# A change to a kernel

A Trainium2 kernel in raw Bass. Each change is traced through the code before it is run; then its result is given, and at the end why.

## The inputs

From the reference program:

~~~python
kernel_name = 'mk_adaln_attn_ffn_d1_seqx_r8_ee9bc7'
~~~

The reference program's inputs, by name, type and shape:

~~~text
x: float32 [8, 128, 512]
condB_codebook: float32 [8]
itok_B_0_7: int32 [8]
L0_cond_weight: float32 [512, 512]
L0_cond_scale_log: float32 [512, 4, 1]
L0_cond_lora_A: float32 [64, 512]
L0_cond_lora_B: float32 [512, 64]
L0_attn_Wqkv: float32 [512, 384]
L0_attn_bqkv: float32 [384]
L0_attn_Wo: float32 [128, 512]
L0_attn_bo: float32 [512]
L0_cond2_W: float32 [512, 512]
L0_cond2_Wr: float32 [8, 512]
L0_cond2_A: float32 [8, 16, 512]
L0_cond2_B: float32 [8, 512, 16]
L0_ffn_qweight: int32 [512, 512]
L0_ffn_scale: float32 []
L0_ffn_zero_point: float32 []
L0_ffn_bias: float32 [512]
~~~

## The kernel

This version passes the check below. Parts that the changes do not touch are left out, as marked.

~~~python
from contextlib import ExitStack
import concourse.bass as bass
from concourse import mybir
F32 = mybir.dt.float32
F32R = mybir.dt.float32r
I32 = mybir.dt.int32
U32 = mybir.dt.uint32
ALU = mybir.AluOpType
ACT = mybir.ActivationFunctionType
AX = mybir.AxisListType
P = 128
def block_kernel(nc, small_in, lora_in, hl_t, x_t, cond_w, q_t, moe_w, wo_t, exp_b, wqkv, ffn_bias, lang, out):
    BATCH, SEQ, C = out.shape
    CT = C // P
    HALVES = 2
    TPH = BATCH // HALVES
    HT = TPH * SEQ
    PAIRS = BATCH // 2
    PT = 2 * SEQ
    D = wo_t.shape[2]
    RANK = P // 2
    E, R = 8, 16
    ER = E * R
    HL = hl_t.shape[2]
    LEVELS = 8
    CUTS = LEVELS - 1
    GROUPS = CT * CT
    SOFTMAX_SCALE = float(D) ** -0.5
    LORA_SCALE = 32.0 / 64.0
    CUT_GAIN = 2.0 ** 40
    LANG_BIAS = 5.0
    EXPERT_SCALE = 32.0 / 16.0
    CODEBOOK_FLOOR = 1e-8
    WARM_UP = 26
    X_LOADS = ("x0", "x0", "x1", "x1", "x2", "x2", "x2", "x2")
    HL_PARTS = ((0, 1), (2, 3), (4,), (5, 6, 7))
    assert SEQ == P and D == P and ER == P and HL == ER + E and HT == 512 and C == 512
    assert x_t.shape == (PAIRS, P, CT, PT)
    with ExitStack() as ctx:
        def sb(name, shape, dt=F32):
            return ctx.enter_context(nc.sbuf_tensor(name, shape, dt))
        def sem(name):
            return ctx.enter_context(nc.semaphore(name))
        SMALL = small_in.shape[1]
# ... lines 45 to 53 left out
        levels = sb("levels", [P, LEVELS])
        cuts = sb("cuts", [P, CUTS])
        cut_bias = sb("cut_bias", [P, CUTS])
        ident = sb("ident", [P, P])
        ident_r = sb("ident_r", [P, P], F32R)
        lora = sb("lora", [P, 2, C])
        hlT = sb("hlT", [P, CT, HL])
        xT = sb("xT", [P, PAIRS, CT, PT])
        xT_hi = sb("xT_hi", [P, CT, BATCH * SEQ], F32R)
        xT_lo = sb("xT_lo", [P, CT, BATCH * SEQ], F32R)
        lora_hi, lora_lo = xT_lo[0:RANK, 0:2, HT:HT + C], xT_lo[0:RANK, 2:4, HT:HT + C]
        cond_n = sb("cond_n", [P, CT, C])
        q_i = sb("q_i", [P, CT, C], I32)
        moe = sb("moe", [P, CT, C])
        wqkv_n = sb("wqkv_n", [P, CT, 3 * D])
        split_a_hi = sb("split_a_hi", [P, CT, C], F32R)
        split_a_lo = sb("split_a_lo", [P, CT, C], F32R)
        split_b_hi = sb("split_b_hi", [P, CT, C], F32R)
        split_b_lo = sb("split_b_lo", [P, CT, C], F32R)
        G_hi = sb("G_hi", [P, CT, C], F32R)
        G_lo = sb("G_lo", [P, CT, C], F32R)
        wqkv_hi = sb("wqkv_hi", [P, CT, 3 * D], F32R)
        wqkv_lo = sb("wqkv_lo", [P, CT, 3 * D], F32R)
        expb = sb("expb", [P, CT, ER])
        woT = sb("woT", [P, CT, D])
        def as_tiles(ap):
            return ap.rearrange("p (t n) -> p t n", t=CT)
        woT_hi = as_tiles(sb("woT_hi", [P, C], F32R)[:, :])
        woT_lo = as_tiles(sb("woT_lo", [P, C], F32R)[:, :])
        ones = sb("ones", [P, P])
        ones_r = sb("ones_r", [P, P], F32R)
        bo_G = sb("bo_G", [P, C])
        bo_G_hi = sb("bo_G_hi", [P, C], F32R)
        bo_G_lo = sb("bo_G_lo", [P, C], F32R)
        bo_HL = sb("bo_HL", [P, HL])
        Bf_hi = sb("Bf_hi", [P, C], F32R)
        Bf_lo = sb("Bf_lo", [P, C], F32R)
        woG_hi = sb("woG_hi", [P, C], F32R)[:, :]
        woG_lo = sb("woG_lo", [P, C], F32R)[:, :]
        woHL = sb("woHL", [D, HL])
        boG = sb("boG", [P, C])
        y_bias = ffn_bias_bc
        hl_bias = sb("hl_bias", [P, HL])
        delta = sb("delta", [P, CT, C])
        cond_work = sb("cond_work", [P, 2, CT, C])
        level = cond_work[:, 0, :, :]
        beyond = [cond_work[:, 1, 2 * n:2 * n + 2, :].rearrange("p t n -> p (t n)") for n in range(2)]
        beyond.append(lora[:, :, :].rearrange("p a n -> p (a n)"))
        w_ffn = q_i[:, :, :].bitcast(F32)
        def place(ap, n):
            return ap[:, 2 * n:2 * n + 2, :]
        qT, kT = place(cond_n, 0), place(cond_n, 1)
        vT, v = place(delta, 0), place(delta, 1)
        probs, probsT = place(moe, 0), place(moe, 1)
        oT, gh = place(q_i, 0).bitcast(F32), place(q_i, 1).bitcast(F32)
        oT_hi, ghT_hi = place(split_a_hi, 0), place(split_a_hi, 1)
        oT_lo, ghT_lo = place(split_a_lo, 0), place(split_a_lo, 1)
        neg_max = sb("neg_max", [P, BATCH])
        row_sum = sb("row_sum", [P, BATCH])
# ... lines 113 to 123 left out
        EARLY = 7
        psum = [ctx.enter_context(nc.psum_tensor(f"psum{b}", [P, 512], F32)) for b in range(8)]
        LOADS = (["small", "lora_b", "lora_a", "hlT", "x0", "x1", "x2", "woT", "exp_b", "wqkv", "ffn_bias", "lang"]
                 + [f"{n}{o}" for n in ("q", "moe") for o in range(CT)] + ["cond_w0", "cond_w1"])
        loaded = {n: sem(f"ld_{n}") for n in LOADS}
        delta_done = sem("delta_done")
        G_done = sem("G_done")
        Bf_done = sem("Bf_done")
        woG_done = sem("woG_done")
        woHL_done = sem("woHL_done")
        boG_done = sem("boG_done")
        boHL_done = sem("boHL_done")
        xhl_done = sem("xhl_done")
        M_done = sem("M_done")
        qkvT_done = sem("qkvT_done")
        v_done = sem("v_done")
        scores_done = sem("scores_done")
        probsT_done = sem("probsT_done")
        oT_done = sem("oT_done")
        hl_done = sem("hl_done")
        ghT_done = sem("ghT_done")
        y_done = sem("y_done")
        lora_hi_ready = sem("lora_hi_ready")
        scale_ready = sem("scale_ready")
        level_set = sem("level_set")
        delta_ready = sem("delta_ready")
        beyond_ready = sem("beyond_ready")
        Bf_hi_ready = sem("Bf_hi_ready")
        woG_hi_ready = sem("woG_hi_ready")
        woT_hi_ready = sem("woT_hi_ready")
        xT_hi_ready = sem("xT_hi_ready")
        G_hi_ready = sem("G_hi_ready")
        hl_raw_ready = sem("hl_raw_ready")
        woHL_ready = sem("woHL_ready")
        boG_ready = sem("boG_ready")
        hl_bias_ready = sem("hl_bias_ready")
        wqkv_hi_ready = sem("wqkv_hi_ready")
        w_eff_hi_ready = sem("w_eff_hi_ready")
        M_hi_ready = sem("M_hi_ready")
        qkvT_ready = sem("qkvT_ready")
        v_ready = sem("v_ready")
        exp_ready = sem("exp_ready")
        probsT_ready = sem("probsT_ready")
        oT_ready = sem("oT_ready")
        oT_hi_ready = sem("oT_hi_ready")
        top_exp_ready = sem("top_exp_ready")
        ghT_hi_ready = sem("ghT_hi_ready")
        dve_step = sem("dve_step")
        lora_lo_ready = sem("lora_lo_ready")
        levels_ready = sem("levels_ready")
        picks_ready = sem("picks_ready")
        cut_bias_ready = sem("cut_bias_ready")
        w_ready = sem("w_ready")
        ident_r_ready = sem("ident_r_ready")
        norm_first_ready = sem("norm_first_ready")
        picked = sem("picked")
        G_lo_ready = sem("G_lo_ready")
        Bf_lo_ready = sem("Bf_lo_ready")
        woG_lo_ready = sem("woG_lo_ready")
        lang_hot_ready = sem("lang_hot_ready")
        inv_scale_ready = sem("inv_scale_ready")
        wd_ready = sem("wd_ready")
        w_eff_ready = sem("w_eff_ready")
        w_eff_lo_ready = sem("w_eff_lo_ready")
        bo_G_ready = sem("bo_G_ready")
        bo_HL_ready = sem("bo_HL_ready")
        M_lo_ready = sem("M_lo_ready")
        max_ready = sem("max_ready")
        probs_ready = sem("probs_ready")
        oT_lo_ready = sem("oT_lo_ready")
        logits_ready = sem("logits_ready")
        hl_read = sem("hl_read")
        top_diff_ready = sem("top_diff_ready")
        gh_ready = sem("gh_ready")
        ghT_lo_ready = sem("ghT_lo_ready")
        y_ready = sem("y_ready")
        pool_step = sem("pool_step")
        ident_ready = sem("ident_ready")
        ones_ready = sem("ones_ready")
        y_bias_ready = sem("y_bias_ready")
        norm_late_ready = sem("norm_late_ready")
        level_late_set = sem("level_late_set")
        xT_lo_ready = sem("xT_lo_ready")
        woT_lo_ready = sem("woT_lo_ready")
        wqkv_ready = sem("wqkv_ready")
        hl_x_ready = sem("hl_x_ready")
        stored = sem("stored")
        block = ctx.enter_context(nc.Block())
        @block.sync
        def _(sp):
            def load(name, dst, src):
                sp.dma_start(dst, src).then_inc(loaded[name], 16)
            def load_proj_weights(o):
                load(f"q{o}", q_i[:, o, :], q_t[:, o, :])
                load(f"moe{o}", moe[:, o, :], moe_w[:, o, :])
            load("lora_b", lora[0:RANK, 0, :], lora_in[0:RANK, 0, :])
            load("small", small[:, :], small_in)
            load("cond_w0", cond_n[:, 0:2, :], cond_w[:, 0:2, :])
            load("hlT", hlT[:, :, :], hl_t)
            load("x0", xT[:, 0, :, :], x_t[0])
# ... lines 224 to 228 left out
            load("x1", xT[:, 1, :, :], x_t[1])
            load("woT", woT[:, :, :], wo_t)
            load("exp_b", expb[:, :, :], exp_b)
            load("wqkv", wqkv_n[:, :, :], wqkv)
            load("x2", xT[:, 2:4, :, :].rearrange("p h t n -> p h (t n)"), x_t[2:4].rearrange("h p t n -> p h (t n)"))
# ... lines 234 to 244 left out
        def g_block(ap, g):
            return ap[:, g // CT, (g % CT) * P:(g % CT + 1) * P]
        def x_pair(pair):
            return slice(pair * PT, (pair + 1) * PT)
        def half(ap, h):
            return ap[:, 2 * h:2 * h + 2, :].rearrange("p t n -> p (t n)")
        def blocks(h):
            return cond_n[:, 2 * h:2 * h + 2, :].rearrange("p t (g n) -> p (t g) n", n=P)
        def nth(j, h):
            return CUTS * h + j
        @block.scalar
        def _(act):
            def rounded(hi, full, ready):
                act.activation(hi, full, ACT.Copy).then_inc(ready, 1)
            act.dma_start(lora[0:RANK, 1, :], lora_in[0:RANK, 1, :]).then_inc(loaded["lora_a"], 16)
            for n, name in enumerate(("lora_b", "lora_a")):
                act.wait_ge(loaded[name], 16)
                rounded(lora_hi[:, n, :], lora[0:RANK, n, :], lora_hi_ready)
            act.wait_ge(loaded["small"], 16)
            act.activation(scale, scale, ACT.Exp).then_inc(scale_ready, 1)
            def set_level():
                act.wait_ge(ones_ready, 1)
                act.wait_ge(levels_ready, 1)
                act.activation(half(level, 0), ones[:, 0:1].to_broadcast([P, 2 * C]), ACT.Identity,
                               bias=levels[:, 0:1], scale=0.0).then_inc(level_set, 1)
            def beyond_cut(j, h):
                n = nth(j, h)
                if (j, h) == (0, 0):
                    act.wait_ge(norm_first_ready, 1)
                    act.wait_ge(cut_bias_ready, 1)
                elif j == 0:
                    act.wait_ge(norm_late_ready, 1)
                if n >= len(beyond):
                    act.wait_ge(picked, n - len(beyond) + 1)
                act.activation(beyond[n % len(beyond)], half(cond_n, h), ACT.Relu, bias=cut_bias[:, j:j + 1], scale=CUT_GAIN)\
                   .then_inc(beyond_ready, 1)
            def x_hi(pair):
                act.wait_ge(loaded[X_LOADS[2 * pair]], 16)
                act.wait_ge(loaded[X_LOADS[2 * pair + 1]], 16)
                rounded(xT_hi[:, :, x_pair(pair)], xT[:, pair, :, :], xT_hi_ready)
            def hl_raw(part, bank, at=0):
                ts = HL_PARTS[part]
                act.wait_ge(xhl_done, part + 1)
                act.activation(hl[:, ts[0]:ts[-1] + 1, :],
                               psum[bank][:, at:at + len(ts) * HL].rearrange("p (t n) -> p t n", t=len(ts)),
                               ACT.Copy).then_inc(hl_raw_ready, 1)
            def delta_out(o):
                act.wait_ge(delta_done, o + 1)
                act.activation(delta[:, o, :], psum[o][:, :], ACT.Copy, scale=LORA_SCALE).then_inc(delta_ready, 1)
            def w_eff_hi(o):
                act.wait_ge(w_eff_ready, o + 1)
                rounded(split_a_hi[:, o, :], level[:, o, :], w_eff_hi_ready)
            def wqkv_round(o):
                act.wait_ge(loaded["wqkv"], 16)
                rounded(wqkv_hi[:, o, :], wqkv_n[:, o, :], wqkv_hi_ready)
            set_level()
            for o in range(CT):
                delta_out(o)
            beyond_cut(0, 0)
            beyond_cut(1, 0)
            beyond_cut(2, 0)
            hl_raw(0, 4)
            beyond_cut(3, 0)
            x_hi(0)
            beyond_cut(4, 0)
            beyond_cut(5, 0)
            beyond_cut(6, 0)
            act.wait_ge(loaded["woT"], 16)
            rounded(woT_hi, woT[:, :, :], woT_hi_ready)
            beyond_cut(0, 1)
            wqkv_round(0)
            beyond_cut(1, 1)
            w_eff_hi(0)
            w_eff_hi(1)
            wqkv_round(1)
            wqkv_round(2)
            beyond_cut(2, 1)
            for i in range(CT):
                act.wait_ge(G_done, i + 1)
                rounded(G_hi[:, i, :], psum[i][:, :], G_hi_ready)
            hl_raw(1, 5)
            wqkv_round(3)
            beyond_cut(3, 1)
            x_hi(1)
            act.wait_ge(Bf_done, 1)
            act.activation(Bf_hi[:, :], psum[4][:, :], ACT.Copy, scale=EXPERT_SCALE).then_inc(Bf_hi_ready, 1)
            act.wait_ge(woHL_done, 1)
            act.wait_ge(xhl_done, 3)
            act.activation(woHL[:, :], psum[6][:, 0:HL], ACT.Copy).then_inc(woHL_ready, 1)
            hl_raw(2, 6, HL)
            beyond_cut(4, 1)
            beyond_cut(5, 1)
            act.wait_ge(woG_done, 1)
            rounded(woG_hi, psum[0][:, :], woG_hi_ready)
            beyond_cut(6, 1)
            w_eff_hi(2)
            w_eff_hi(3)
            x_hi(2)
            x_hi(3)
            for i in range(CT):
                act.wait_ge(M_done, i + 1)
                act.activation(split_b_hi[:, i, 0:3 * D], psum[i][:, 0:3 * D], ACT.Copy).then_inc(M_hi_ready, 1)
            def qkv_out(h, which, bank, n):
                act.wait_ge(qkvT_done, n)
                if which == 2:
                    act.activation(vT[:, h, :], psum[bank][:, :], ACT.Copy).then_inc(qkvT_ready, 1)
                else:
                    act.activation((qT, kT)[which][:, h, :], psum[bank][:, :], ACT.Identity,
                                   bias=qkv_bias[:, which:which + 1]).then_inc(qkvT_ready, 1)
            def v_out(h, bank):
                act.wait_ge(v_done, h + 1)
                act.activation(v[:, h, :], psum[bank][:, :], ACT.Copy).then_inc(v_ready, 1)
            def exps(h, bank):
                act.wait_ge(max_ready, h + 1)
                for b in range(TPH):
                    n = TPH * h + b
                    act.activation(probs[:, h, b * P:(b + 1) * P], psum[bank][:, b * P:(b + 1) * P], ACT.Exp,
                                   bias=neg_max[:, n:n + 1], scale=SOFTMAX_SCALE,
                                   accum_out=row_sum[:, n:n + 1]).then_inc(exp_ready, 1)
            def probsT_out(h, bank):
                act.wait_ge(probsT_done, h + 1)
                act.activation(probsT[:, h, :], psum[bank][:, :], ACT.Copy).then_inc(probsT_ready, 1)
            def oT_out(h, bank):
                act.wait_ge(oT_done, h + 1)
                act.activation(oT[:, h, :], psum[bank][:, :], ACT.Identity, bias=qkv_bias[:, 2:3])\
                   .then_inc(oT_ready, 1)
                act.wait_ge(oT_ready, h + 1)
                act.activation(oT_hi[:, h, :], oT[:, h, :], ACT.Copy).then_inc(oT_hi_ready, 1)
            def top_exps(h):
                act.wait_ge(top_diff_ready, h + 1)
                act.activation(top_exp[:, TPH * h:TPH * (h + 1)], top_exp[:, TPH * h:TPH * (h + 1)], ACT.Exp)\
                   .then_inc(top_exp_ready, 1)
            def ghT_out(h, bank):
                act.wait_ge(ghT_done, h + 1)
                act.activation(ghT_hi[:, h, :], psum[bank][:, :], ACT.Copy).then_inc(ghT_hi_ready, 1)
# ... lines 380 to 396 left out
            v_out(1, 2)
            hl_raw(3, 3)
            probsT_out(1, 0)
            oT_out(1, 1)
# ... lines 401 to 403 left out
        def _(pool):
            steps = [0]
            def alone(ins):
                steps[0] += 1
                ins.then_inc(pool_step, 1)
                pool.wait_ge(pool_step, steps[0])
            def rest(lo, full, hi, ready):
                pool.tensor_tensor(lo, full, hi, ALU.subtract).then_inc(ready, 1)
            alone(pool.memset(ident[:, :], 0.0))
            pool.affine_select(out=ident[:, :], in_=ident[:, :], compare_op=ALU.not_equal, fill=1.0,
                               base=0, pattern=[[-1, P]], channel_multiplier=1).then_inc(ident_ready, 1)
            pool.memset(ones[:, :], 1.0).then_inc(ones_ready, 1)
            for e in range(E):
                pool.memset(expert_no[:, e:e + 1], float(e)).then_inc(ident_ready, 1)
            def x_lo(pair):
                pool.wait_ge(xT_hi_ready, pair + 1)
                rest(xT_lo[:, :, x_pair(pair)], xT[:, pair, :, :], xT_hi[:, :, x_pair(pair)], xT_lo_ready)
            def wqkv_rest(o):
                pool.wait_ge(wqkv_hi_ready, o + 1)
                rest(wqkv_lo[:, o, :], wqkv_n[:, o, :], wqkv_hi[:, o, :], wqkv_ready)
            pool.wait_ge(wd_ready, 2)
            pool.wait_ge(inv_scale_ready, 1)
            pool.wait_ge(picked, 2)
            pool.tensor_tensor(blocks(1), blocks(1), inv_scale[:, GROUPS // 2:GROUPS].unsqueeze(2).to_broadcast(
                [P, GROUPS // 2, P]), ALU.mult).then_inc(norm_late_ready, 1)
            pool.wait_ge(picked, 4)
            pool.tensor_copy(half(level, 1), levels[:, 0:1].to_broadcast([P, 2 * C])).then_inc(level_late_set, 1)
            pool.wait_ge(picked, 5)
            x_lo(0)
            pool.wait_ge(woT_hi_ready, 1)
            pool.wait_ge(w_eff_ready, 2)
            rest(woT_lo, woT[:, :, :], woT_hi, woT_lo_ready)
            pool.wait_ge(picked, CUTS + 1)
            wqkv_rest(0)
            pool.wait_ge(G_hi_ready, 1)
            wqkv_rest(1)
            wqkv_rest(2)
            pool.wait_ge(w_eff_lo_ready, 2)
            wqkv_rest(3)
            pool.wait_ge(picked, CUTS + 3)
            x_lo(1)
            x_lo(2)
            x_lo(3)
            def hl_x(part):
                ts = HL_PARTS[part]
                t = slice(ts[0], ts[-1] + 1)
                pool.wait_ge(hl_raw_ready, part + 1)
                pool.wait_ge(hl_bias_ready, 1)
                alone(pool.tensor_tensor(hl[:, t, :], hl[:, t, :],
                                         hl_bias[:, :].unsqueeze(1).to_broadcast([P, len(ts), HL]), ALU.add))
                pool.wait_ge(lang_hot_ready, 1)
                pool.tensor_tensor(hl[:, t, ER:HL], hl[:, t, ER:HL], lang_hot[:, t, :], ALU.add)\
                    .then_inc(hl_x_ready, 1)
            hl_x(0)
            hl_x(1)
            hl_x(2)
            pool.wait_ge(boG_ready, 1)
            pool.wait_ge(loaded["ffn_bias"], 16)
            pool.tensor_tensor(y_bias[:, :], boG[:, :], ffn_bias_bc[:, :], ALU.add).then_inc(y_bias_ready, 1)
            hl_x(3)
        @block.vector
        def _(dve):
            steps = [0]
            def mark(ins):
                steps[0] += 1
                ins.then_inc(dve_step, 1)
                return steps[0]
            def alone(ins):
                dve.wait_ge(dve_step, mark(ins))
            def lora_rest(n):
                dve.wait_ge(lora_hi_ready, n + 1)
                dve.tensor_tensor(lora_lo[:, n, :], lora[0:RANK, n, :], lora_hi[:, n, :], ALU.subtract)\
                   .then_inc(lora_lo_ready, 1)
            dve.wait_ge(loaded["small"], 16)
            mark(dve.tensor_reduce(cb_tmp[:, 0:1], cb, AX.X, ALU.max))
            alone(dve.tensor_reduce(cb_tmp[:, 1:2], cb, AX.X, ALU.min))
# ... lines 480 to 484 left out
            dve.wait_ge(levels_ready, 1)
            alone(dve.tensor_tensor(cuts[:, :], levels[:, 1:LEVELS], levels[:, 0:CUTS], ALU.add))
            cuts_at = mark(dve.tensor_scalar(cuts[:, :], cuts[:, :], 0.5, None, ALU.mult))
            lora_rest(0)
# ... lines 489 to 491 left out
            def bo_hl():
                dve.wait_ge(loaded["hlT"], 16)
                at = mark(dve.tensor_scalar(bo_HL[:, :], hlT[:, 0, :], bo_col[:, 0:1], None, ALU.mult))
                for c in range(1, CT):
                    dve.wait_ge(dve_step, at)
                    ins = dve.scalar_tensor_tensor(bo_HL[:, :], hlT[:, c, :], bo_col[:, c:c + 1], bo_HL[:, :],
                                                   ALU.mult, ALU.add)
                    if c == CT - 1:
                        ins.then_inc(bo_HL_ready, 1)
                    else:
                        at = mark(ins)
            def keep(j, op, k):
                return mark(dve.tensor_tensor(cuts[:, j:j + 1], cuts[:, j:j + 1], cuts[:, k:k + 1], op))
            def w_full(o):
                dve.wait_ge(loaded[f"q{o}"], 16)
                dve.tensor_scalar(w_ffn[:, o, :], q_i[:, o, :], zero_point, ffn_scal, ALU.subtract, ALU.mult)\
                   .then_inc(w_ready, 1)
            def w_delta(h):
                t = slice(2 * h, 2 * h + 2)
                dve.wait_ge(loaded[f"cond_w{h}"], 16)
                dve.wait_ge(delta_ready, 2 * (h + 1))
                dve.tensor_tensor(cond_n[:, t, :], cond_n[:, t, :], delta[:, t, :], ALU.add).then_inc(wd_ready, 1)
            def pick(j, h):
                n = nth(j, h)
                dve.wait_ge(beyond_ready, n + 1)
                if n == 0:
                    dve.wait_ge(picks_ready, 1)
                    dve.wait_ge(level_set, 1)
                elif j == 0:
                    dve.wait_ge(level_late_set, 1)
                else:
                    dve.wait_ge(picked, n)
                dve.copy_predicated(half(level, h), beyond[n % len(beyond)].bitcast(I32),
                                    psum[EARLY][:, j + 1:j + 2].to_broadcast([P, 2 * C])).then_inc(picked, 1)
            def w_eff(o):
                dve.wait_ge(picked, nth(CUTS - 1, o // 2) + 1)
                for g in range(CT * o, CT * (o + 1)):
                    ins = dve.scalar_tensor_tensor(g_block(level, g), g_block(level, g), scale[:, g:g + 1],
                                                   g_block(delta, g), ALU.mult, ALU.add)
                ins.then_inc(w_eff_ready, 1)
            def w_eff_lo(o):
                dve.wait_ge(w_eff_hi_ready, o + 1)
                dve.tensor_tensor(split_a_lo[:, o, :], level[:, o, :], split_a_hi[:, o, :], ALU.subtract)\
                   .then_inc(w_eff_lo_ready, 1)
            def G_rest(i):
                dve.wait_ge(G_hi_ready, i + 1)
                dve.tensor_tensor(G_lo[:, i, :], psum[i][:, :], G_hi[:, i, :], ALU.subtract).then_inc(G_lo_ready, 1)
            dve.wait_ge(dve_step, cuts_at)
            keep(1, ALU.min, 3)
# ... lines 541 to 547 left out
            keep(4, ALU.min, 5)
            kept = keep(6, ALU.max, 5)
            dve.wait_ge(dve_step, kept)
            alone(dve.tensor_tensor(cuts[:, 2:3], cuts[:, 2:3], cuts[:, 3:4], ALU.min))
            dve.tensor_scalar(cut_bias[:, :], cuts[:, :], -CUT_GAIN, None, ALU.mult).then_inc(cut_bias_ready, 1)
            w_delta(0)
            dve.wait_ge(wd_ready, 1)
            dve.wait_ge(inv_scale_ready, 1)
            dve.tensor_tensor(blocks(0), blocks(0), inv_scale[:, 0:GROUPS // 2].unsqueeze(2).to_broadcast(
                [P, GROUPS // 2, P]), ALU.mult).then_inc(norm_first_ready, 1)
            w_full(0)
            bo_hl()
            pick(0, 0)
            w_full(1)
            pick(1, 0)
            w_delta(1)
            pick(2, 0)
            pick(3, 0)
            w_full(2)
            pick(4, 0)
            w_full(3)
            pick(5, 0)
            pick(6, 0)
            w_eff(0)
            w_eff(1)
            pick(0, 1)
            pick(1, 1)
            for i in range(CT):
                G_rest(i)
            w_eff_lo(0)
            w_eff_lo(1)
            pick(2, 1)
            pick(3, 1)
            dve.wait_ge(Bf_hi_ready, 1)
            dve.scalar_tensor_tensor(Bf_lo[:, :], psum[4][:, :], EXPERT_SCALE, Bf_hi[:, :], ALU.mult, ALU.subtract)\
               .then_inc(Bf_lo_ready, 1)
            pick(4, 1)
            pick(5, 1)
            dve.wait_ge(woG_hi_ready, 1)
            dve.tensor_tensor(woG_lo, psum[0][:, :], woG_hi, ALU.subtract).then_inc(woG_lo_ready, 1)
            pick(6, 1)
            w_eff(2)
# ... lines 590 to 592 left out
            for i in range(CT):
                dve.wait_ge(M_hi_ready, i + 1)
                dve.tensor_tensor(split_b_lo[:, i, 0:3 * D], psum[i][:, 0:3 * D], split_b_hi[:, i, 0:3 * D],
                                  ALU.subtract).then_inc(M_lo_ready, 1)
            dve.wait_ge(loaded["lang"], 16)
            alone(dve.tensor_copy(lang_f[:, :], lang_i[:, :]))
            dve.wait_ge(ident_ready, 1 + E)
# ... lines 600 to 613 left out
            dve.wait_ge(bo_G_ready, 1)
            dve.tensor_tensor(bo_G_lo[:, :], bo_G[:, :], bo_G_hi[:, :], ALU.subtract).then_inc(bo_G_ready, 1)
            def softmax_max(h, bank):
                dve.wait_ge(scores_done, h + 1)
                m = neg_max[:, TPH * h:TPH * (h + 1)]
                alone(dve.tensor_reduce(m, psum[bank][:, :].rearrange("p (b k) -> p b k", b=TPH), AX.X, ALU.max))
                dve.tensor_scalar(m, m, -SOFTMAX_SCALE, None, ALU.mult).then_inc(max_ready, 1)
            def softmax_norm(h):
                dve.wait_ge(exp_ready, TPH * (h + 1))
                s = row_sum[:, TPH * h:TPH * (h + 1)]
                alone(dve.reciprocal(s, s))
                pr = probs[:, h, :].rearrange("p (b k) -> p b k", b=TPH)
                dve.tensor_tensor(pr, pr, s.unsqueeze(2).to_broadcast([P, TPH, P]), ALU.mult).then_inc(probs_ready, 1)
            def o_lo(h):
                dve.wait_ge(oT_hi_ready, h + 1)
                dve.tensor_tensor(oT_lo[:, h, :], oT[:, h, :], oT_hi[:, h, :], ALU.subtract).then_inc(oT_lo_ready, 1)
            def gating(h, banks):
                t0 = TPH * h
                T = slice(t0, t0 + TPH)
                def add_o(pair, cols):
                    p = hl[:, t0 + 2 * pair:t0 + 2 * pair + 2, cols]
                    o = psum[banks[pair]][:, 0:2 * HL].rearrange("p (t n) -> p t n", t=2)[:, :, cols]
                    return dve.tensor_tensor(p, o, p, ALU.add)
                for pair in range(2):
                    dve.wait_ge(hl_done, 2 * h + pair + 1)
                    dve.wait_ge(hl_x_ready, pair + 1 if h == 0 else len(HL_PARTS))
                    add_o(pair, slice(ER, HL)).then_inc(logits_ready, 1)
                for t in range(t0, t0 + TPH):
                    dve.wait_ge(logits_ready, 2 * h + (t - t0) // 2 + 1)
                    last = mark(dve.max(top[:, t, :], hl[:, t, ER:HL]))
                dve.wait_ge(dve_step, last)
                dve.tensor_tensor(top_exp[:, T], top[:, T, 1], top[:, T, 0], ALU.subtract).then_inc(top_diff_ready, 1)
                for t in range(t0, t0 + TPH):
                    last = mark(dve.max_index(top_at[:, t, :], top[:, t, :], hl[:, t, ER:HL]))
                add_o(0, slice(0, ER)).then_inc(hl_read, 1)
                dve.wait_ge(dve_step, last)
                nos = expert_no[:, :].unsqueeze(1).to_broadcast([P, TPH, E])
                def over_experts(ap):
                    return ap.unsqueeze(2).to_broadcast([P, TPH, E])
                mark(dve.tensor_tensor(gate[:, T, :], nos, over_experts(top_at[:, T, 0]), ALU.is_equal))
                hot = mark(dve.tensor_tensor(gate2[:, T, :], nos, over_experts(top_at[:, T, 1]), ALU.is_equal))
                add_o(1, slice(0, ER)).then_inc(hl_read, 1)
                dve.wait_ge(top_exp_ready, h + 1)
                dve.wait_ge(dve_step, hot)
# ... lines 658 to 665 left out
                dve.tensor_tensor(gh[:, h, :].rearrange("p (t e r) -> p t e r", t=TPH, e=E),
                                  hl[:, T, 0:ER].rearrange("p t (e r) -> p t e r", e=E),
                                  gate[:, T, :].unsqueeze(3).to_broadcast([P, TPH, E, R]), ALU.mult)\
                   .then_inc(gh_ready, 1)
            def gh_lo(h, bank):
                dve.wait_ge(ghT_hi_ready, h + 1)
                dve.tensor_tensor(ghT_lo[:, h, :], psum[bank][:, :], ghT_hi[:, h, :], ALU.subtract)\
                   .then_inc(ghT_lo_ready, 1)
            def y_store(t, n=slice(0, C)):
                dve.wait_ge(y_done, t + 1)
                dve.wait_ge(y_bias_ready, 1)
                dve.tensor_tensor(y_out[:, t, n], psum[4 + t % 4][:, n], y_bias[:, n], ALU.add).then_inc(y_ready, 1)
# ... lines 678 to 694 left out
        def _(pe):
            def three(out_ap, l_hi, l_lo, r_hi, r_lo, first, last):
                pe.matmul(out_ap, l_hi, r_hi, start=first, stop=False)
                pe.matmul(out_ap, l_hi, r_lo, start=False, stop=False)
                return pe.matmul(out_ap, l_lo, r_hi, start=False, stop=last)
            pe.wait_ge(ident_ready, 1)
            for _ in range(WARM_UP):
                pe.transpose(psum[6][:, 0:P], ident[:, :], ident[:, :])
            pe.wait_ge(lora_hi_ready, 2)
            for o in range(CT):
                s = slice(o * P, (o + 1) * P)
                pe.matmul(psum[o][:, :], lora_hi[:, 0, s], lora_hi[:, 1, :], start=True, stop=False)
            pe.wait_ge(lora_lo_ready, 2)
            for o in range(CT):
                s = slice(o * P, (o + 1) * P)
                pe.matmul(psum[o][:, :], lora_lo[:, 0, s], lora_hi[:, 1, :], start=False, stop=False)
                pe.matmul(psum[o][:, :], lora_hi[:, 0, s], lora_lo[:, 1, :], start=False, stop=True)\
                  .then_inc(delta_done, 1)
            def x_hl(part, bank, batches=None, base=0):
                for t in (batches or HL_PARTS[part]):
                    pe.wait_ge(loaded[X_LOADS[t]], 16)
                    at, s = base + (t - HL_PARTS[part][0]) * HL, slice(t % 2 * SEQ, (t % 2 + 1) * SEQ)
                    for c in range(CT):
                        mm = pe.matmul(psum[bank][:, at:at + HL], xT[:, t // 2, c, s], hlT[:, c, :],
                                       start=(c == 0), stop=(c == CT - 1))
                if t == HL_PARTS[part][-1]:
                    mm.then_inc(xhl_done, 1)
            def G_product(o):
                pe.wait_ge(w_ready, o + 1)
                pe.wait_ge(loaded[f"moe{o}"], 16)
                for i in range(CT):
                    s = slice(i * P, (i + 1) * P)
                    if o == 0:
                        pe.wait_ge(delta_ready, i + 1)
                    pe.matmul(psum[i][:, :], moe[:, o, s], w_ffn[:, o, :], start=(o == 0), stop=False)
                    if o == CT - 1:
                        pe.matmul(psum[i][:, s], ident_r[:, :], ident_r[:, :], start=False, stop=True)\
                          .then_inc(G_done, 1)
            pe.wait_ge(loaded["hlT"], 16)
            x_hl(0, 4)
            G_product(0)
            G_product(1)
            G_product(2)
            pe.wait_ge(ident_r_ready, 1)
            G_product(3)
            x_hl(1, 5)
            pe.wait_ge(loaded["woT"], 16)
            for c in range(CT):
                mm = pe.matmul(psum[6][:, 0:HL], woT[:, c, :], hlT[:, c, :], start=(c == 0), stop=(c == CT - 1))
            mm.then_inc(woHL_done, 1)
            x_hl(2, 6, base=HL)
            pe.wait_ge(loaded["exp_b"], 16)
            pe.wait_ge(hl_raw_ready, 1)
            for o in range(CT):
                mm = pe.matmul(psum[4][:, :], expb[:, o, :], w_ffn[:, o, :], start=(o == 0), stop=(o == CT - 1))
            mm.then_inc(Bf_done, 1)
            def y_x(t, channels=range(CT)):
                for c in channels:
                    s = slice(t * SEQ, (t + 1) * SEQ)
                    three(psum[4 + t % 4][:, :], xT_hi[:, c, s], xT_lo[:, c, s], G_hi[:, c, :], G_lo[:, c, :],
                          c == 0, False)
            def y_o(t):
                h, s = t // TPH, slice((t % TPH) * SEQ, (t % TPH + 1) * SEQ)
                three(psum[4 + t % 4][:, :], oT_hi[:, h, s], oT_lo[:, h, s], woG_hi, woG_lo, False, False)
            def y_gh(t):
                h, s = t // TPH, slice((t % TPH) * SEQ, (t % TPH + 1) * SEQ)
                three(psum[4 + t % 4][:, :], ghT_hi[:, h, s], ghT_lo[:, h, s], Bf_hi[:, :], Bf_lo[:, :], False, True)\
                    .then_inc(y_done, 1)
            def M_product(o):
                pe.wait_ge(wqkv_ready, o + 1)
                pe.wait_ge(w_eff_lo_ready, o + 1)
                for i in range(CT):
                    s = slice(i * P, (i + 1) * P)
                    mm = three(psum[i][:, 0:3 * D], split_a_hi[:, o, s], split_a_lo[:, o, s], wqkv_hi[:, o, :],
                               wqkv_lo[:, o, :], o == 0, o == CT - 1)
                    if o == CT - 1:
                        mm.then_inc(M_done, 1)
            pe.wait_ge(woT_lo_ready, 1)
            for c in range(CT):
                pe.wait_ge(G_lo_ready, c + 1)
                mm = three(psum[0][:, :], woT_hi[:, c, :], woT_lo[:, c, :], G_hi[:, c, :], G_lo[:, c, :],
                           c == 0, c == CT - 1)
                if c == CT - 1:
                    mm.then_inc(woG_done, 1)
                if c == 0:
                    pe.wait_ge(xT_lo_ready, 1)
# ... lines 781 to 792 left out
            M_product(3)
            pe.wait_ge(picked, HALVES * CUTS)
            y_x(3)
            def qkv(h, which, bank):
                for i in range(CT):
                    if (h, which) == (0, 0):
                        pe.wait_ge(M_lo_ready, i + 1)
                    m = slice(which * D, (which + 1) * D)
                    s = slice(h * HT, (h + 1) * HT)
                    mm = three(psum[bank][:, :], split_b_hi[:, i, m], split_b_lo[:, i, m], xT_hi[:, i, s],
                               xT_lo[:, i, s], i == 0, i == CT - 1)
                mm.then_inc(qkvT_done, 1)
            def v_rows(h, bank):
                for b in range(TPH):
                    mm = pe.transpose(psum[bank][:, b * P:(b + 1) * P], vT[:, h, b * P:(b + 1) * P], ident[:, :])
                mm.then_inc(v_done, 1)
            def scores(h, bank):
                for b in range(TPH):
                    s = slice(b * P, (b + 1) * P)
                    mm = pe.matmul(psum[bank][:, s], qT[:, h, s], kT[:, h, s], start=True, stop=True)
                mm.then_inc(scores_done, 1)
            def probs_turn(h, bank):
                pe.wait_ge(probs_ready, h + 1)
                for b in range(TPH):
                    s = slice(b * P, (b + 1) * P)
                    mm = pe.transpose(psum[bank][:, s], probs[:, h, s], ident[:, :])
                mm.then_inc(probsT_done, 1)
            def attend(h, bank):
                pe.wait_ge(probsT_ready, h + 1)
                pe.wait_ge(v_ready, h + 1)
                for b in range(TPH):
                    s = slice(b * P, (b + 1) * P)
                    mm = pe.matmul(psum[bank][:, s], v[:, h, s], probsT[:, h, s], start=True, stop=True)
                mm.then_inc(oT_done, 1)
            def o_hl(h, pair, bank):
                for t in range(2):
                    s = slice((2 * pair + t) * P, (2 * pair + t + 1) * P)
                    mm = pe.matmul(psum[bank][:, t * HL:(t + 1) * HL], oT[:, h, s], woHL[:, :], start=True, stop=True)
                mm.then_inc(hl_done, 1)
            def gh_turn(h, bank):
                pe.wait_ge(gh_ready, h + 1)
                for b in range(TPH):
                    s = slice(b * P, (b + 1) * P)
                    mm = pe.transpose(psum[bank][:, s], gh[:, h, s], ident[:, :])
                mm.then_inc(ghT_done, 1)
            qkv(0, 0, 0)
            qkv(0, 1, 1)
# ... lines 840 to 843 left out
            pe.wait_ge(bo_HL_ready, 1)
            pe.matmul(psum[1][:, 0:HL], ones[:, :], bo_HL[:, :], start=True, stop=True).then_inc(boHL_done, 1)
            pe.wait_ge(xT_lo_ready, PAIRS)
            qkv(1, 2, 0)
# ... lines 848 to 850 left out
            pe.wait_ge(bo_G_ready, 2)
            pe.matmul(psum[1][:, :], ones_r[:, :], bo_G_hi[:, :], start=True, stop=False)
            pe.matmul(psum[1][:, :], ones_r[:, :], bo_G_lo[:, :], start=False, stop=True).then_inc(boG_done, 1)
            probs_turn(0, 3)
            pe.wait_ge(v_ready, 1)
# ... lines 856 to 907 left out
_INPUTS = ["small", "lora", "hl_t", "x_t", "cond_w", "q_t", "moe_w", "wo_t", "exp_b", "wqkv", "ffn_bias", "lang"]
def layouts(i):
    import numpy as np
    a = {n: np.asarray(v) for n, v in i.items()}
    def tiles(m):
        return m.reshape(-1, P, m.shape[-1]).transpose(1, 0, 2)
    def all_rows(v):
        return np.broadcast_to(v.reshape(1, -1), (P, v.size))
    def columns(v):
        return v.reshape(-1, P).T
# ... lines 918 to 921 left out
    laid = {
# ... lines 923 to 932 left out
        "wo_t": tiles(a["L0_attn_Wo"].T),
        "exp_b": tiles(a["L0_cond2_B"].transpose(1, 0, 2).reshape(ch, n_exp * rank)),
        "wqkv": tiles(a["L0_attn_Wqkv"]),
        "ffn_bias": a["L0_ffn_bias"],
# ... lines 937 to 939 left out
def kernel(**inputs):
    import concourse.bacc as bacc
    from concourse.bass_utils import run_bass_kernel_spmd
    nc = bacc.Bacc("TRN2", target_bir_lowering=False, num_devices=1)
    arrays = layouts(inputs)
    args = [nc.dram_tensor("in_" + n, a.shape, mybir.dt.from_np(a.dtype), kind="ExternalInput").ap()
            for n, a in arrays.items()]
    out = nc.dram_tensor("out", inputs["x"].shape, F32, kind="ExternalOutput").ap()
    block_kernel(nc, *args, out)
    result = run_bass_kernel_spmd(nc, [{"in_" + n: a for n, a in arrays.items()}], core_ids=[0])
    return result.results[0]["out"]
~~~

## The check

Each version is built for the chip and then run in the instruction-level simulator with its race detector on. The run must end, and the outputs must be finite and agree with the reference within bounds. A version can fail by a data race, a semaphore race, a deadlock, NaN or inf, wrong values, a read of memory that it has not written, or a refusal by the build. The simulator fills memory that was never written with NaN and refuses most reads of bytes that still belong to an earlier tile.

## Change 1, to the kernel above

~~~diff
--- before.py
+++ after.py
@@ -75,6 +75,8 @@
         wqkv_hi = sb("wqkv_hi", [P, CT, 3 * D], F32R)
         wqkv_lo = sb("wqkv_lo", [P, CT, 3 * D], F32R)
         expb = sb("expb", [P, CT, ER])
+        expb_hi = sb("expb_hi", [P, CT, ER], F32R)
+        expb_lo = sb("expb_lo", [P, CT, ER], F32R)
         woT = sb("woT", [P, CT, D])
         def as_tiles(ap):
             return ap.rearrange("p (t n) -> p t n", t=CT)
@@ -88,8 +90,8 @@
         bo_HL = sb("bo_HL", [P, HL])
         Bf_hi = sb("Bf_hi", [P, C], F32R)
         Bf_lo = sb("Bf_lo", [P, C], F32R)
-        woG_hi = sb("woG_hi", [P, C], F32R)[:, :]
-        woG_lo = sb("woG_lo", [P, C], F32R)[:, :]
+        woG_hi = expb_hi[:, :, :].rearrange("p t n -> p (t n)")
+        woG_lo = expb_lo[:, :, :].rearrange("p t n -> p (t n)")
         woHL = sb("woHL", [D, HL])
         boG = sb("boG", [P, C])
         y_bias = ffn_bias_bc
@@ -144,6 +146,9 @@
         ghT_done = sem("ghT_done")
         y_done = sem("y_done")
         lora_hi_ready = sem("lora_hi_ready")
+        moe_hi_ready = sem("moe_hi_ready")
+        w_hi_ready = sem("w_hi_ready")
+        expb_hi_ready = sem("expb_hi_ready")
         scale_ready = sem("scale_ready")
         level_set = sem("level_set")
         delta_ready = sem("delta_ready")
@@ -174,6 +179,7 @@
         picks_ready = sem("picks_ready")
         cut_bias_ready = sem("cut_bias_ready")
         w_ready = sem("w_ready")
+        w_lo_ready = sem("w_lo_ready")
         ident_r_ready = sem("ident_r_ready")
         norm_first_ready = sem("norm_first_ready")
         picked = sem("picked")
@@ -203,6 +209,8 @@
         y_bias_ready = sem("y_bias_ready")
         norm_late_ready = sem("norm_late_ready")
         level_late_set = sem("level_late_set")
+        moe_lo_ready = sem("moe_lo_ready")
+        expb_lo_ready = sem("expb_lo_ready")
         xT_lo_ready = sem("xT_lo_ready")
         woT_lo_ready = sem("woT_lo_ready")
         wqkv_ready = sem("wqkv_ready")
@@ -262,6 +270,12 @@
                 rounded(lora_hi[:, n, :], lora[0:RANK, n, :], lora_hi_ready)
             act.wait_ge(loaded["small"], 16)
             act.activation(scale, scale, ACT.Exp).then_inc(scale_ready, 1)
+            def moe_hi(o):
+                act.wait_ge(loaded[f"moe{o}"], 16)
+                rounded(split_a_hi[:, o, :], moe[:, o, :], moe_hi_ready)
+            def w_hi(o):
+                act.wait_ge(w_ready, o + 1)
+                rounded(split_b_hi[:, o, :], w_ffn[:, o, :], w_hi_ready)
             def set_level():
                 act.wait_ge(ones_ready, 1)
                 act.wait_ge(levels_ready, 1)
@@ -302,13 +316,21 @@
                 delta_out(o)
             beyond_cut(0, 0)
             beyond_cut(1, 0)
+            hl_raw(0, 4)
+            moe_hi(1)
+            w_hi(1)
             beyond_cut(2, 0)
-            hl_raw(0, 4)
             beyond_cut(3, 0)
+            moe_hi(2)
+            beyond_cut(4, 0)
+            w_hi(2)
+            moe_hi(3)
+            beyond_cut(5, 0)
+            w_hi(3)
+            beyond_cut(6, 0)
             x_hi(0)
-            beyond_cut(4, 0)
-            beyond_cut(5, 0)
-            beyond_cut(6, 0)
+            act.wait_ge(loaded["exp_b"], 16)
+            rounded(expb_hi[:, 1:CT, :], expb[:, 1:CT, :], expb_hi_ready)
             act.wait_ge(loaded["woT"], 16)
             rounded(woT_hi, woT[:, :, :], woT_hi_ready)
             beyond_cut(0, 1)
@@ -421,26 +443,36 @@
             def wqkv_rest(o):
                 pool.wait_ge(wqkv_hi_ready, o + 1)
                 rest(wqkv_lo[:, o, :], wqkv_n[:, o, :], wqkv_hi[:, o, :], wqkv_ready)
+            def moe_rest(o):
+                pool.wait_ge(moe_hi_ready, o)
+                rest(split_a_lo[:, o, :], moe[:, o, :], split_a_hi[:, o, :], moe_lo_ready)
+            pool.wait_ge(picked, 1)
+            moe_rest(1)
             pool.wait_ge(wd_ready, 2)
             pool.wait_ge(inv_scale_ready, 1)
             pool.wait_ge(picked, 2)
             pool.tensor_tensor(blocks(1), blocks(1), inv_scale[:, GROUPS // 2:GROUPS].unsqueeze(2).to_broadcast(
                 [P, GROUPS // 2, P]), ALU.mult).then_inc(norm_late_ready, 1)
             pool.wait_ge(picked, 4)
+            moe_rest(2)
+            pool.wait_ge(picked, 5)
+            moe_rest(3)
+            pool.wait_ge(picked, 6)
             pool.tensor_copy(half(level, 1), levels[:, 0:1].to_broadcast([P, 2 * C])).then_inc(level_late_set, 1)
-            pool.wait_ge(picked, 5)
+            pool.wait_ge(expb_hi_ready, 1)
+            pool.wait_ge(w_eff_ready, 2)
+            rest(expb_lo[:, 1:CT, :], expb[:, 1:CT, :], expb_hi[:, 1:CT, :], expb_lo_ready)
+            pool.wait_ge(woT_hi_ready, 1)
+            rest(woT_lo, woT[:, :, :], woT_hi, woT_lo_ready)
             x_lo(0)
-            pool.wait_ge(woT_hi_ready, 1)
-            pool.wait_ge(w_eff_ready, 2)
-            rest(woT_lo, woT[:, :, :], woT_hi, woT_lo_ready)
-            pool.wait_ge(picked, CUTS + 1)
             wqkv_rest(0)
-            pool.wait_ge(G_hi_ready, 1)
+            pool.wait_ge(w_eff_lo_ready, 2)
             wqkv_rest(1)
+            pool.wait_ge(picked, CUTS + 3)
             wqkv_rest(2)
-            pool.wait_ge(w_eff_lo_ready, 2)
+            pool.wait_ge(picked, CUTS + 4)
             wqkv_rest(3)
-            pool.wait_ge(picked, CUTS + 3)
+            pool.wait_ge(picked, CUTS + 5)
             x_lo(1)
             x_lo(2)
             x_lo(3)
@@ -506,6 +538,10 @@
                 dve.wait_ge(loaded[f"q{o}"], 16)
                 dve.tensor_scalar(w_ffn[:, o, :], q_i[:, o, :], zero_point, ffn_scal, ALU.subtract, ALU.mult)\
                    .then_inc(w_ready, 1)
+            def w_lo(o):
+                dve.wait_ge(w_hi_ready, o)
+                dve.tensor_tensor(split_b_lo[:, o, :], w_ffn[:, o, :], split_b_hi[:, o, :], ALU.subtract)\
+                   .then_inc(w_lo_ready, 1)
             def w_delta(h):
                 t = slice(2 * h, 2 * h + 2)
                 dve.wait_ge(loaded[f"cond_w{h}"], 16)
@@ -562,11 +598,14 @@
             pick(1, 0)
             w_delta(1)
             pick(2, 0)
+            w_lo(1)
+            w_full(2)
             pick(3, 0)
-            w_full(2)
+            w_full(3)
             pick(4, 0)
-            w_full(3)
+            w_lo(2)
             pick(5, 0)
+            w_lo(3)
             pick(6, 0)
             w_eff(0)
             w_eff(1)
@@ -720,13 +759,21 @@
                 if t == HL_PARTS[part][-1]:
                     mm.then_inc(xhl_done, 1)
             def G_product(o):
-                pe.wait_ge(w_ready, o + 1)
-                pe.wait_ge(loaded[f"moe{o}"], 16)
+                if o == 0:
+                    pe.wait_ge(w_ready, 1)
+                    pe.wait_ge(loaded["moe0"], 16)
+                else:
+                    pe.wait_ge(w_lo_ready, o)
+                    pe.wait_ge(moe_lo_ready, o)
                 for i in range(CT):
                     s = slice(i * P, (i + 1) * P)
                     if o == 0:
                         pe.wait_ge(delta_ready, i + 1)
-                    pe.matmul(psum[i][:, :], moe[:, o, s], w_ffn[:, o, :], start=(o == 0), stop=False)
+                    if o == 0:
+                        pe.matmul(psum[i][:, :], moe[:, o, s], w_ffn[:, o, :], start=True, stop=False)
+                    else:
+                        three(psum[i][:, :], split_a_hi[:, o, s], split_a_lo[:, o, s],
+                              split_b_hi[:, o, :], split_b_lo[:, o, :], False, False)
                     if o == CT - 1:
                         pe.matmul(psum[i][:, s], ident_r[:, :], ident_r[:, :], start=False, stop=True)\
                           .then_inc(G_done, 1)
@@ -745,8 +792,11 @@
             x_hl(2, 6, base=HL)
             pe.wait_ge(loaded["exp_b"], 16)
             pe.wait_ge(hl_raw_ready, 1)
-            for o in range(CT):
-                mm = pe.matmul(psum[4][:, :], expb[:, o, :], w_ffn[:, o, :], start=(o == 0), stop=(o == CT - 1))
+            pe.matmul(psum[4][:, :], expb[:, 0, :], w_ffn[:, 0, :], start=True, stop=False)
+            pe.wait_ge(expb_lo_ready, 1)
+            for o in range(1, CT):
+                mm = three(psum[4][:, :], expb_hi[:, o, :], expb_lo[:, o, :], split_b_hi[:, o, :],
+                           split_b_lo[:, o, :], False, o == CT - 1)
             mm.then_inc(Bf_done, 1)
             def y_x(t, channels=range(CT)):
                 for c in channels:
~~~

### Trace

1. Hunks, in order.
 - Buffers: `expb_hi`, `expb_lo`, each [128,4,128] F32R, are added; `woG_hi`, `woG_lo` become views of them.
 - Semaphores: `moe_hi_ready`, `w_hi_ready`, `expb_hi_ready`, `w_lo_ready`, `moe_lo_ready`, `expb_lo_ready`.
 - ACT: `moe_hi(o)` writes `split_a_hi[:, o, :]`, `w_hi(o)` writes `split_b_hi[:, o, :]`, for o = 1..3; `hl_raw(0, 4)` moves earlier, `x_hi(0)` later; `expb_hi` tiles 1..3 are rounded.
 - Pool: `moe_rest(1..3)` writes `split_a_lo`; `expb_lo` is added; waits on `picked` and the order of `x_lo(0)` and `wqkv_rest` change; a `G_hi_ready` wait and a `picked >= CUTS + 1` wait go.
 - DVE: `w_lo(1..3)` writes `split_b_lo`; `w_full(2)`, `w_full(3)` move.
 - PE: `G_product(1..3)` uses `three` on the split buffers, banks 0..3; Bf in bank 4 uses `three` for o = 1..3.

2. Space. Each new buffer takes 4*128*4 = 2048 bytes per partition, and the two removed `woG` buffers took 512*4 = 2048 each. The net is zero.

3. Does the `woG` alias overwrite expert data still needed? PE reads `expb_hi` and `expb_lo` in the Bf matmuls, which precede the woG matmuls on PE. The Trainium skill's TensorE page says matmuls complete in program order, so `woG_done` covers the Bf reads. ACT writes `woG_hi` after `act.wait_ge(woG_done, 1)`, and DVE writes `woG_lo` after `woG_hi_ready`. Pool's read of `expb_hi` for the remainder is covered by `expb_lo_ready`, which PE waits for before Bf. Tile 0 of both buffers is unwritten, but Bf reads only tiles 1..3 of them and the woG writes fill all 512 columns. The alias is ordered.

4. Can ACT, DVE and Pool block one another at the start of the picks? ACT issues cuts 0 and 1, then `hl_raw(0, 4)`, which needs `xhl_done` 1; PE gives it from `x_hl(0, 4)` before any G product. `w_hi(1)` needs `w_ready` 2: DVE reaches `w_full(1)` after `pick(0, 0)`, which needs one cut. `w_hi(2)` needs `w_ready` 3: `w_full(2)` follows `pick(2, 0)` (cut 2, issued) and `w_lo(1)` (`w_hi_ready` 1, given). `w_hi(3)` needs 4: `w_full(3)` follows `pick(3, 0)`, whose cut 3 is issued before. `w_lo(2)` and `w_lo(3)` wait for 2 and 3, each given by ACT before it needs a later pick: cut 5 needs `picked` 3, cut 6 needs 4. Pool's `picked` 1, 2, 4, 5, 6 rise from these same picks. No cycle here.

5. Later Pool waits. `expb_hi_ready` comes from ACT after `x_hi(0)`. `w_eff_ready` 2 follows seven picks. `w_eff_lo_ready` 2 needs `G_hi_ready` 4 through `G_rest`; ACT gives that after `beyond_cut(2, 1)`, which needs `picked` 7. PE's G products need `moe_lo_ready` 3 and `w_lo_ready` 3, which come earlier. `picked` 12 is `pick(4, 1)`, after Bf, and Bf waits only for `expb_lo_ready`, earlier on Pool. That closes as well.

6. Semaphore counts. `moe_rest(o)` waits `moe_hi_ready >= o`, and each increment comes from ACT in order 1, 2, 3; `w_lo` and G do likewise. One engine increments each, so no other increment can meet a wait.

7. Operands. `three` uses F32R pairs of [128,128] by [128,512], one bank. F32R remainders written by Pool and DVE lie in SBUF, so Pool's lack of PSUM access is not touched. Bf's first matmul is plain F32 with start True; the rest accumulate into bank 4, after `hl_raw_ready` 1.

8. The reuse of `split_b`. Its next writers are the M copies after `M_done`, later on PE than Bf. The remainder in `split_b_lo` is rewritten by DVE after `M_hi_ready`. These are ordered behind Bf's reads.

9. The reuse of `split_a_lo`. `w_eff_lo(0)` and `w_eff_lo(1)` come after the four `G_rest` calls on DVE, each behind `G_hi_ready` and so behind `G_done`. `G_product(3)` has then read everything, the last bank included. Ordered.

10. The reuse of `split_a_hi`. Now `G_product(1)` reads `split_a_hi[:, 1, s]` for i = 0..3, twice in each `three`. ACT rewrites tile 1 with `w_eff_hi(1)`: `act.wait_ge(w_eff_ready, o + 1)` and then `rounded(split_a_hi[:, o, :], level[:, o, :], w_eff_hi_ready)`. Which wait puts this write behind PE's reads? ACT's order is `beyond_cut(0, 1)`, `wqkv_round(0)`, `beyond_cut(1, 1)`, `w_eff_hi(0)`, `w_eff_hi(1)`, two rounds, `beyond_cut(2, 1)`, and only then `act.wait_ge(G_done, i + 1)`. The write precedes that wait.

11. Is there an indirect path from PE? `w_eff_ready` 2 is DVE's `w_eff(1)`, behind `picked` 7 and, in DVE order, behind `w_lo(3)`. `w_lo` waits for ACT; picks wait for ACT's cuts and Pool's `level_late_set`; `w_delta` waits for `delta_ready`. None rests on a G matmul. ACT's own earlier waits on PE are `delta_done` 4 and `xhl_done` 1, both signalled before `G_product(0)`. `norm_late_ready` on Pool waits for `wd_ready`, `inv_scale_ready` and `picked` 2 after `moe_rest(1)`, so it orders Pool's read of tile 1 but says nothing of PE. DVE's omitted lines that precede the picks run before the seven picks, whose printed order contains no G wait.

12. Which tiles are hit? Tile 0 is not used for moe, so `w_eff_hi(0)` is harmless. Tiles 2 and 3 are rewritten after `woG_done`, so after all G products. Only tile 1 is open: PE waits for `w_lo_ready` 1 and `moe_lo_ready` 1, then reads at its own pace, possibly late if `G_product(0)` is held by `moe0`. In ordinary timing PE is probably past it, since several picks separate the two, so values would likely be right; still nothing states the order.

13. Weighing. Space, the `woG` alias, the semaphore counts and progress all hold. The unordered pair is PE's read of `split_a_hi[:, 1, :]` in `G_product(1)` against ACT's write in `w_eff_hi(1)`. It exists in the program whatever the schedule, and a detector working from orderings should report it; only a detector judging actual overlap would miss it. The forecast is a data race.

Verdict before the run: it fails with a data race (chance of passing: 12 in 100).

### Result

The version failed with a data race.

~~~text
RaceCondition: Single-core race (core 0)
WRITE(split_a_hi) without proper synchronization with prior op READ(split_a_hi) which is PE instruction #52, but this WRITE is only synchronized with PE instructions through #46.
Prior Instruction I-732 :  PE Matmult out=[dt.float32@psum0_set:[[512, 128], [1, 512]]] in=[dt.float32r@split_b_lo_set+512:[[2048, 128], [1, 512]], dt.float32r@split_a_hi_set+512:[[2048, 128], [1, 128]]] start_tensor_calc=False stop_tensor_calc=False tile_size=(128, 128) tile_position=(0, 0) 
Current Instruction I-156 : ACT Activation wait:S[w_eff_ready]>=2 out=[dt.float32r@split_a_hi_set+512:[[2048, 128], [1, 512]]] in=[dt.float32@cond_work_set+512:[[4096, 128], [1, 512]], 0, 1, 0] func=ActivationFunctionType.Copy  update:S[w_eff_hi_ready]++1
  F
~~~

## Trying a fix

Steps 10 to 12 found this: the message's offset 512 is tile 1 of `split_a_hi`, its `w_eff_ready` >= 2 belongs to `w_eff_hi(1)`, and PE #52 lies beyond #46. ACT needs a PE completion after `G_product(1)`; `G_done` 1 supplies it without moving any write.

~~~diff
--- before.py
+++ after.py
@@ -338,4 +338,5 @@
             beyond_cut(1, 1)
             w_eff_hi(0)
+            act.wait_ge(G_done, 1)
             w_eff_hi(1)
             wqkv_round(1)
~~~

`G_done` 1 comes from `G_product(3)`, behind all reads in `G_product(1)`. That product needs `w_lo_ready` 3 and `moe_lo_ready` 3, both reachable before ACT's new wait, so no cycle appears; `ident_r_ready` is likely given before the picks. PE alone raises `G_done`, in order, so its later increments are safe. No space is added. Tiles 2 and 3 already follow `woG_done`. The remaining risk is a hidden race or left-out lines. Chance of passing: 90 in 100.

The patched version passed the check.

The run confirms that `G_done` 1 closes the race and that no second fault followed in the simulator; the patched version was not run on a chip. The patch cures the fault. It gives up the overlap of `w_eff_hi(1)`, and of `wqkv_round(1)`, `wqkv_round(2)` and `beyond_cut(2, 1)` behind it on ACT, with the G matmuls before that signal. The try marked its word on `ident_r_ready`, which rests on left-out lines, as likely.

## Why change 1 failed

The deciding rule, from the message and the code, is that an overwrite by another engine needs a wait, direct or through a chain of waits, that can pass only after the last read. The Trainium skill's TensorE page says matmuls complete in program order, so one later PE signal covers all reads of tile 1. Before the change the G products read `moe` and `w_ffn` directly, so the early `w_eff_hi` met no reader.

A run on a chip could give wrong values. The Trainium skill's architecture page calls unsynchronised access a real hazard, and a late PE would put `w_eff` values into G. How often is not known.

The trace in hindsight. The forecast was right. Step 10 decided it by finding the write of tile 1 ahead of the `G_done` wait, and step 11 closed the indirect paths.

Step 5 is false in "Bf waits only for `expb_lo_ready`": the Bf block also has `pe.wait_ge(loaded["exp_b"], 16)` and `pe.wait_ge(hl_raw_ready, 1)`. Both are met without Pool's later waits, so its conclusion about progress stands.

Step 11 names Pool's `level_late_set` among the waits of the picks behind `w_eff_ready` 2. Of the picks only `pick(0, 1)` waits for it, and DVE issues that after `w_eff(1)`, so it is not on this path; the step's conclusion stands.

Step 11 rested in part on DVE's left-out lines, and step 12's "probably past it" is a timing guess. The first result settles the doubt whether an ordering existed.

To carry over. When a change gives an existing buffer an earlier use, take each old writer of that buffer and check, tile by tile, that something orders it behind the new reader's last read. For a reader on another engine, that is a wait ahead of the writer on its own queue, which may rest on that read directly or through other engines.
